# Quantised attention, top-two low-rank experts, grouped-query attention, experts again

A Trainium2 kernel in Tile, and a series of changes to it. Each change is traced through the code, then its result is given.

The kernel runs attention with quantised weights over two 512-row sequences, then a top-two low-rank expert layer, a second grouped-query attention and the expert layer again. The second attention is a loop of 102 steps over 32 pairs: `maxima` finds score maxima, `maxima_in` moves them into `qs`, `probabilities` follows six steps behind with transposed scores and `Exp`, and `weighted_b` calls queued in `due` multiply by the padded values in `vpads`. A generator named `side` is advanced by `pace` units a step and threads projections, `output_b` and expert matmuls between them, while `quotients` advances each pending `divided` once a step. Inside the loop `tc.manual_schedule` fixes the PE instructions of each step in traced order. Data dependencies between engines carry semaphores, and each pool hands out its slots by tag in the order of first writes.

## The inputs

The reference program's inputs, by name, type and shape:

~~~text
L0_attn_a_hidden_states: float32 [2, 512, 512]
L0_attn_a_q_codes: int32 [512, 4096]
L0_attn_a_q_scales: float32 [4, 4096]
L0_attn_a_k_codes: int32 [512, 1024]
L0_attn_a_k_scales: float32 [4, 1024]
L0_attn_a_v_codes: int32 [512, 1024]
L0_attn_a_v_scales: float32 [4, 1024]
L0_attn_a_o_codes: int32 [4096, 512]
L0_attn_a_o_scales: float32 [32, 512]
L0_attn_b_Wq: float32 [512, 512]
L0_attn_b_Wk: float32 [512, 128]
L0_attn_b_Wv: float32 [512, 128]
L0_attn_b_Wo: float32 [512, 512]
L0_ffn_gate_w: float32 [8, 512]
L0_ffn_lora_A: float32 [8, 64, 512]
L0_ffn_lora_B: float32 [8, 512, 64]
~~~

## The kernel

This version passes the check below.

~~~python
from contextlib import ExitStack
import numpy as np
import concourse.bass as bass
import concourse.tile as tile
from concourse import mybir
from concourse.bass import ts
from concourse.masks import make_causal_mask, make_identity
from concourse._compat import with_exitstack
F32 = mybir.dt.float32
I32 = mybir.dt.int32
F32R = mybir.dt.float32r
AF = mybir.ActivationFunctionType
ALU = mybir.AluOpType
AX = mybir.AxisListType
PSUM = bass.MemoryType.PSUM
P = 128
B, S, DM = 2, 512, 512
NT = S // P
NC = DM // P
A_NH, A_NKV, A_HD = 32, 8, 128
A_G = A_NH // A_NKV
U = 512
B_NH, B_NKV, B_HD = 32, 8, 16
B_G = B_NH // B_NKV
STRIP = 32
NE, RANK = 8, 64
EPS = 1e-5
MASK = -1e30
@with_exitstack
def kernel_body(
    ctx: ExitStack,
    tc: tile.TileContext,
    x_in: bass.AP,
    q_codes: bass.AP,
    q_scales: bass.AP,
    k_codes: bass.AP,
    k_scales: bass.AP,
    v_codes: bass.AP,
    v_scales: bass.AP,
    o_codes: bass.AP,
    o_scales: bass.AP,
    wq_b: bass.AP,
    wkv_b: bass.AP,
    wo_b: bass.AP,
    gate_w: bass.AP,
    lora_a: bass.AP,
    lora_b: bass.AP,
    rope_a: bass.AP,
    rope_b: bass.AP,
    out: bass.AP,
):
    nc = tc.nc
    const = ctx.enter_context(tc.tile_pool(name="const", bufs=1))
    big = ctx.enter_context(tc.tile_pool(name="big", bufs=2))
    small = ctx.enter_context(tc.tile_pool(name="small", bufs=4))
    x = {}
    def load_x(which, b, pool, tag):
        xb = pool.tile([P, NT, DM], F32, tag=tag, name=f"x_{which}_{b}")
        for t in range(NT):
            nc.sync.dma_start(xb[:, t, :], x_in[b, ts(t, P), :])
            x[b, t] = xb[:, t, :]
    ident = const.tile([P, P], F32, tag="ident", name="ident")
    make_identity(nc, ident)
    mask = const.tile([P, P], F32, tag="mask", name="mask")
    make_causal_mask(nc, mask, MASK)
    tri = const.tile([P, S], F32, tag="tri", name="tri")
    nc.gpsimd.memset(tri[:, : S - P], 0.0)
    nc.gpsimd.tensor_copy(tri[:, S - P :], mask)
    eps = const.tile([P, 1], F32, tag="eps", name="eps")
    nc.gpsimd.memset(eps, EPS)
    root = const.tile([P, 1], F32, tag="root", name="root")
    nc.scalar.activation(root, eps, AF.Sqrt)
    order = const.tile([P, NE], F32, tag="order", name="order")
    for e in range(NE):
        nc.gpsimd.memset(order[:, e : e + 1], float(NE - e))
    def norm_transposed(b, which, pool, tag, take=None):
        var = small.tile([P, NT, 2], F32, tag="mv", name=f"mv_{which}_{b}")
        for t in range(NT):
            st = small.tile([P, 6], F32, tag="st", name=f"st_{which}_{b}_{t}")
            nc.vector.bn_stats(st, x[b, t])
            nc.vector.bn_aggr(var[:, t, :], st)
        std = small.tile([P, NT], F32, tag="std", name=f"std_{which}_{b}")
        nc.scalar.activation(std, var[:, :, 1], AF.Sqrt, bias=eps)
        rstd = small.tile([P, NT], F32, tag="rstd", name=f"rstd_{which}_{b}")
        nc.vector.reciprocal(rstd, std)
        xT = None if take else xtp.tile([P, NC, S], F32, tag="xnT", name=f"xnT_{which}_{b}")
        for t in range(NT):
            xn = x[b, t] if take else lnp.tile([P, DM], F32, tag="xn", name=f"xn_{which}_{b}_{t}")
            nc.vector.tensor_scalar(
                xn, x[b, t], var[:, t, 0:1], rstd[:, t : t + 1], ALU.subtract, ALU.mult
            )
            pt = pool.tile([P, NC, P], F32, tag=tag, name=f"pxT_{which}_{b}_{t}")
            for c in range(NC):
                nc.tensor.transpose(pt[:, c, :], xn[:, ts(c, P)], ident)
            if take:
                take(t, pt)
            else:
                nc.scalar.copy(xT[:, :, ts(t, P)], pt)
        return xT
    homes, banks, lora = {}, [], {}
    def place(kind, shape, name):
        if kind == "bank":
            pool, tag = banks[0]
            banks.append(banks.pop(0))
        else:
            pool, tag = homes[kind]
        return pool.tile(shape, F32, tag=tag, name=name)
    gw = const.tile([P, NC, STRIP], F32, tag="gw", name="gw")
    nc.gpsimd.memset(gw, 0.0)
    fold = const.tile([P, NE], F32, tag="fold", name="fold")
    nc.vector.tensor_reduce(
        fold, ident.rearrange("p (c e) -> p e c", e=STRIP)[:, :NE, :], AX.X, ALU.add
    )
    gate = ctx.enter_context(tc.tile_pool(name="gate", bufs=1))
    def load_lora(pool, tags):
        for k, src in (("a", lora_a), ("b", lora_b)):
            if k in tags:
                lora[k] = pool.tile([P, NC, DM], F32, tag=tags[k], name=f"lora_{k}")
                nc.sync.dma_start(lora[k], src.rearrange("(c p) n -> p c n", p=P))
    def halves(src, hi, lo):
        nc.scalar.copy(hi, src)
        nc.vector.tensor_tensor(lo, src, hi.bitcast(F32), ALU.subtract)
    MM = 0.9
    def norm_parts(b, which):
        var = small.tile([P, NT, 2], F32, tag="mv", name=f"mv_{which}_{b}")
        for t in range(NT):
            st = small.tile([P, 6], F32, tag="st", name=f"st_{which}_{b}_{t}")
            nc.vector.bn_stats(st, x[b, t])
            nc.vector.bn_aggr(var[:, t, :], st)
        std = small.tile([P, NT], F32, tag="std", name=f"std_{which}_{b}")
        nc.scalar.activation(std, var[:, :, 1], AF.Sqrt, bias=eps)
        rstd = small.tile([P, NT], F32, tag="rstd", name=f"rstd_{which}_{b}")
        nc.vector.reciprocal(rstd, std)
        yield 7.0
        xT = place("xT", [P, NC, S], f"xnT_{which}_{b}")
        for t in range(NT):
            xn = place("xn", [P, DM], f"xn_{which}_{b}_{t}")
            nc.vector.tensor_scalar(
                xn, x[b, t], var[:, t, 0:1], rstd[:, t : t + 1], ALU.subtract, ALU.mult
            )
            pt = place("bank", [P, NC, P], f"pxT_{which}_{b}_{t}")
            for c in range(NC):
                nc.tensor.transpose(pt[:, c, :], xn[:, ts(c, P)], ident)
            nc.scalar.copy(xT[:, :, ts(t, P)], pt)
            yield MM
        return xT
    def experts(b, which, store):
        xT = yield from norm_parts(b, which)
        nm = f"{which}_{b}"
        def st(tag, n=1):
            return gate.tile([P, NT, n], F32, tag=tag, name=f"{tag}_{nm}")
        def each(a):
            return a.to_broadcast([P, NT, NE])
        pg = place("bank", [P, S], f"pg_{nm}")
        for c in range(NC):
            nc.tensor.matmul(pg[ts(c, STRIP)], gw[:, c, :], xT[:, c, :], start=True, stop=True)
        shares = place("xn", [P, S], f"shares_{nm}")
        nc.scalar.copy(shares, pg)
        yield MM
        hT = place("hT", [P, NC, S], f"hT_{nm}")
        def ranks(er):
            ph = place("bank", [P, S], f"ph_{nm}_{er}")
            for c in range(NC):
                nc.tensor.matmul(
                    ph, lora["a"][:, c, ts(er, P)], xT[:, c, :], start=(c == 0), stop=(c == NC - 1)
                )
                if c == NC - 1:
                    nc.scalar.copy(hT[:, er, :], ph)
                yield MM
        yield from ranks(0)
        lg = place("bank", [P, NT, NE], f"lg_{nm}")
        for t in range(NT):
            nc.tensor.matmul(lg[:, t, :], shares[:, ts(t, P)], fold, start=True, stop=True)
        mx, pr, den, rden = st("gmx"), st("gp", NE), st("gden"), st("grden")
        nc.vector.tensor_reduce(mx, lg, AX.X, ALU.max)
        nc.vector.tensor_tensor(pr, lg, each(mx), ALU.subtract)
        nc.scalar.activation(pr, pr, AF.Exp)
        nc.vector.tensor_reduce(den, pr, AX.X, ALU.add)
        nc.vector.reciprocal(rden, den)
        nc.vector.tensor_tensor(pr, pr, each(rden), ALU.mult)
        yield MM
        best, hot = [], []
        left = pr
        for n in range(2):
            m, key, km, oh = st(f"m{n}"), st(f"key{n}", NE), st(f"km{n}"), st(f"oh{n}", NE)
            nc.vector.tensor_reduce(m, left, AX.X, ALU.max)
            nc.vector.tensor_tensor(key, left, each(m), ALU.is_equal)
            nc.vector.tensor_tensor(
                key, key, order.unsqueeze(1).to_broadcast([P, NT, NE]), ALU.mult
            )
            nc.vector.tensor_reduce(km, key, AX.X, ALU.max)
            nc.vector.tensor_tensor(oh, key, each(km), ALU.is_equal)
            best.append(m)
            hot.append(oh)
            if n == 0:
                left = st("left", NE)
                nc.vector.scalar_tensor_tensor(left, oh, -2.0, pr, ALU.mult, ALU.add)
        tot, rtot, w = st("tot"), st("rtot"), st("gw", NE)
        nc.vector.tensor_tensor(tot, best[0], best[1], ALU.add)
        nc.vector.reciprocal(rtot, tot)
        nc.vector.tensor_tensor(w, hot[0], hot[1], ALU.add)
        nc.vector.tensor_tensor(w, w, pr, ALU.mult)
        nc.vector.tensor_tensor(w, w, each(rtot), ALU.mult)
        for er in range(1, NC):
            yield from ranks(er)
        for t in range(NT):
            we = place("we", [P, NE, RANK], f"we_{nm}_{t}")
            nc.gpsimd.tensor_copy(we, w[:, t, :].unsqueeze(2).to_broadcast([P, NE, RANK]))
            wef = we.rearrange("p e r -> p (e r)")
            tp = place("bank", [P, NC, P], f"wT_{nm}_{t}")
            for er in range(NC):
                nc.tensor.transpose(tp[:, er, :], wef[:, ts(er, P)], ident)
            part = hT[:, :, ts(t, P)]
            nc.vector.tensor_tensor(part, part, tp, ALU.mult)
            yield MM
        for t in range(NT):
            py = place("bank", [P, DM], f"py_{nm}_{t}")
            for c in range(NC):
                nc.tensor.matmul(
                    py, hT[:, c, ts(t, P)], lora["b"][:, c, :], start=(c == 0), stop=(c == NC - 1)
                )
                if c == NC - 1:
                    nc.vector.tensor_tensor(x[b, t], x[b, t], py, ALU.add)
                    if store:
                        nc.sync.dma_start(out[b, ts(t, P), :], x[b, t])
                yield MM
    with ExitStack() as actx:
        xp = actx.enter_context(tc.tile_pool(name="xa", bufs=1))
        kvp = actx.enter_context(tc.tile_pool(name="kv", bufs=4))
        tabs = actx.enter_context(tc.tile_pool(name="tabs", bufs=1))
        rp = actx.enter_context(tc.tile_pool(name="rope", bufs=2))
        qtp = actx.enter_context(tc.tile_pool(name="qT", bufs=4))
        pp = actx.enter_context(tc.tile_pool(name="p", bufs=2))
        ptp = actx.enter_context(tc.tile_pool(name="pT", bufs=2))
        atp = actx.enter_context(tc.tile_pool(name="attnT", bufs=2))
        accp = actx.enter_context(tc.tile_pool(name="acc", bufs=1))
        wkvp = actx.enter_context(tc.tile_pool(name="wkv", bufs=2))
        wpool = actx.enter_context(tc.tile_pool(name="w", bufs=4))
        ps_tp = actx.enter_context(tc.tile_pool(name="ps_tp", bufs=2, space=PSUM))
        ps_o = actx.enter_context(tc.tile_pool(name="ps_o", bufs=2, space=PSUM))
        ps_mm = actx.enter_context(tc.tile_pool(name="ps_mm", bufs=2, space=PSUM))
        ps_sc = actx.enter_context(tc.tile_pool(name="ps_sc", bufs=2, space=PSUM))
        def own_scales(scales, rows, what):
            sc = rp.tile([P, P], F32, tag="own", name=f"rows_{what}")
            nc.sync.dma_start(sc[:rows], scales.rearrange("u (r d) -> (u r) d", d=P))
            tp = ps_o.tile([P, P], F32, tag="o", name=f"ps_s_{what}")
            nc.tensor.transpose(tp[:, :rows], sc[:rows], ident[:rows, :rows])
            own = tabs.tile([P, P], F32, tag=f"s{what}", name=f"s_{what}")
            nc.vector.tensor_copy(own[:, :rows], tp[:, :rows])
            return own
        def whole(codes, u, what, pool=wpool, gpsimd=False):
            cd = big.tile([P, NC * U], I32, tag="big", name=f"codes_{what}_{u}")
            nc.sync.dma_start(cd, codes[u])
            w = pool.tile([P, NC, U], F32R, tag="w", name=f"w_{what}_{u}")
            wf = w.rearrange("p c n -> p (c n)")
            if gpsimd:
                nc.gpsimd.tensor_scalar(wf, cd, -8.0, 1.0, ALU.add, ALU.mult)
            else:
                nc.scalar.activation(wf, cd, AF.Copy, bias=-8.0)
            return w
        wkv, xh, xl, own = {}, {}, {}, {}
        load_x("a", 0, ptp, "pT")
        own["k"] = own_scales(k_scales, 2 * 4 * NC, "k")
        wkv["k"] = whole(k_codes, 0, "k", wkvp, gpsimd=True)
        own["q"] = own_scales(q_scales, 8 * 4 * NC, "q")
        wq = {0: whole(q_codes, 0, "q")}
        load_x("a", 1, ptp, "pT")
        def two_parts(b):
            xh[b] = xp.tile([P, NC, S], F32R, tag=f"xh{b}", name=f"xh_{b}")
            xl[b] = xp.tile([P, NC, S], F32R, tag=f"xl{b}", name=f"xl_{b}")
            norm_transposed(
                b, "a", ps_tp, "tp",
                lambda t, pt: halves(pt, xh[b][:, :, ts(t, P)], xl[b][:, :, ts(t, P)]),
            )
        two_parts(0)
        tab = tabs.tile([P, 2, S], F32, tag="tab", name="tab")
        nc.sync.dma_start(tab, rope_a)
        own["v"] = own_scales(v_scales, 2 * 4 * NC, "v")
        wkv["v"] = whole(v_codes, 0, "v", wkvp, gpsimd=True)
        two_parts(1)
        so = own_scales(o_scales, A_NH * NC, "o")
        acc = {b: accp.tile([P, NC, S], F32, tag=f"acc{b}", name=f"acc_{b}") for b in range(B)}
        def projected(kind, w, u, h, b, nm):
            r = rp.tile([P, S], F32, tag=f"r{kind}", name=f"r_{nm}")
            for c in range(NC):
                ps = ps_mm.tile([P, S], F32, tag="mm", name=f"ps_{nm}_{c}")
                nc.tensor.matmul(ps, w[:, c, ts(h, A_HD)], xh[b][:, c, :], start=True, stop=False)
                nc.tensor.matmul(ps, w[:, c, ts(h, A_HD)], xl[b][:, c, :], start=False, stop=True)
                n = (u * NC + c) * 4 + h
                s = own[kind][:, n : n + 1]
                if c == 0:
                    nc.scalar.activation(r, ps, AF.Copy, scale=s)
                else:
                    nc.vector.scalar_tensor_tensor(r, ps, s, r, ALU.mult, ALU.add)
                yield
            return r
        def rotated(dst, kind, w, u, h, b, nm):
            r = yield from projected(kind, w, u, h, b, nm)
            rs = rp.tile([P, S], F32, tag=f"rs{kind}", name=f"rs_{nm}")
            nc.vector.tensor_tensor(rs[0:64], r[64:128], tab[64:128, 1, :], ALU.mult)
            nc.vector.tensor_tensor(rs[64:128], r[0:64], tab[0:64, 1, :], ALU.mult)
            nc.gpsimd.tensor_tensor(r, r, tab[:, 0, :], ALU.mult)
            nc.gpsimd.tensor_tensor(dst, r, rs, ALU.add)
            yield
        def values_of(dst, w, u, h, b, nm):
            r = yield from projected("v", w, u, h, b, nm)
            tp = ps_tp.tile([P, NT, P], F32, tag="tp", name=f"tp_{nm}")
            for t in range(NT):
                nc.tensor.transpose(tp[:, t, :], r[:, ts(t, P)], ident)
            nc.scalar.copy(dst, tp)
            yield
        def softmaxed(prs, qT, kT, nm):
            for i in range(NT):
                n = (i + 1) * P
                if i % 2 == 0:
                    den = small.tile([P, 2], F32, tag="den", name=f"den_{nm}_{i}")
                sc = ps_sc.tile([P, S], F32, tag="sc", name=f"sc_{nm}_{i}")
                nc.tensor.matmul(sc[:, :n], qT[:, ts(i, P)], kT[:, :n], start=True, stop=True)
                nmx = small.tile([P, 1], F32, tag="nmx", name=f"nmx_{nm}_{i}")
                nc.vector.tensor_tensor_reduce(
                    sc[:, :n], sc[:, :n], tri[:, S - n :], -(A_HD**-0.5), 3e38,
                    ALU.add, ALU.min, nmx,
                )
                pr = pp.tile([P, n], F32, tag=f"p{i}", name=f"p_{nm}_{i}")
                nc.scalar.activation(
                    pr, sc[:, :n], AF.Exp, bias=nmx, scale=-1.0,
                    accum_out=den[:, i % 2 : i % 2 + 1],
                )
                prs.append(pr)
                if i % 2:
                    rden = small.tile([P, 2], F32, tag="rden", name=f"rden_{nm}_{i}")
                    nc.vector.reciprocal(rden, den)
                    for j in (i - 1, i):
                        nc.gpsimd.tensor_scalar(
                            prs[j], prs[j], rden[:, j % 2 : j % 2 + 1], 1.0, ALU.mult, ALU.mult
                        )
                yield
        def weighted(ah, al, prs, v, nm):
            pT = ptp.tile([P, NT, S], F32, tag="pT", name=f"pT_{nm}")
            for i in range(NT):
                tp = ps_tp.tile([P, NT, P], F32, tag="tp", name=f"tp_{nm}_{i}")
                for j in range(i + 1):
                    nc.tensor.transpose(tp[:, j, :], prs[i][:, ts(j, P)], ident)
                nc.scalar.copy(pT[:, 0 : i + 1, ts(i, P)], tp[:, 0 : i + 1, :])
                yield
            av = ps_tp.tile([P, S], F32, tag="tp", name=f"av_{nm}")
            for j in range(NT):
                nc.tensor.matmul(
                    av[:, j * P :], v[:, j, :], pT[:, j, j * P :], start=(j == 0), stop=(j == NT - 1)
                )
            halves(av, ah, al)
            yield
        def output(w, h, head, b, ah, al, nm):
            for n in range(NC):
                ps = ps_o.tile([P, S], F32, tag="o", name=f"ps_o_{nm}_{n}")
                nc.tensor.matmul(ps, w[:, h, ts(n, P)], ah, start=True, stop=False)
                nc.tensor.matmul(ps, w[:, h, ts(n, P)], al, start=False, stop=True)
                s, to = so[:, head * NC + n : head * NC + n + 1], acc[b][:, n, :]
                if head == 0:
                    nc.scalar.activation(to, ps, AF.Copy, scale=s)
                elif n == 0:
                    part = rp.tile([P, S], F32, tag="part", name=f"part_{nm}")
                    nc.scalar.activation(part, ps, AF.Copy, scale=s)
                    nc.gpsimd.tensor_tensor(to, to, part, ALU.add)
                else:
                    nc.vector.scalar_tensor_tensor(to, ps, s, to, ALU.mult, ALU.add)
                yield
        def in_turn(*stages):
            stages = list(stages)
            while stages:
                stages = [st for st in stages if next(st, stages) is not stages]
        def added(b):
            for t in range(NT):
                tp = place("bank", [P, NC, P], f"px_{b}_{t}")
                for n in range(NC):
                    nc.tensor.transpose(tp[:, n, :], acc[b][:, n, ts(t, P)], ident)
                nc.vector.tensor_tensor(
                    x[b, t], x[b, t], tp.rearrange("p n f -> p (n f)"), ALU.add
                )
                yield
        def paired(stage):
            for _ in range(4):
                next(stage, None)
                next(stage, None)
                yield
        kTs, vs = {}, {}
        def keys_values(g):
            u, h = divmod(g, 4)
            if g == 4:
                wkv["k"] = whole(k_codes, u, "k", wkvp)
                wkv["v"] = whole(v_codes, u, "v", wkvp)
            for b in range(B):
                kTs[g, b] = kvp.tile([P, S], F32, tag="kT", name=f"kT_{g}_{b}")
                vs[g, b] = kvp.tile([P, NT, P], F32, tag="v", name=f"v_{g}_{b}")
                yield from rotated(kTs[g, b], "k", wkv["k"], u, h, b, f"k_{g}_{b}")
                yield from values_of(vs[g, b], wkv["v"], u, h, b, f"v_{g}_{b}")
        def chain(*stages):
            for stage in stages:
                yield from stage
        def some(stage, n):
            for _ in range(n):
                next(stage, None)
                yield
        more = keys_values(0)
        in_turn(some(more, 5))
        units = [(g, b, h) for g in range(A_NKV) for b in range(B) for h in range(A_G)]
        wo, qTs, prs, ats = {}, {}, {}, {}
        for n in range(len(units) + 4):
            turn = []
            def at(lag):
                if 0 <= n - lag < len(units):
                    g, b, h = units[n - lag]
                    return (g, b, h, f"{g}_{b}_{h}")
            if at(3):
                g, b, h, nm = at(3)
                ats[g, b, h] = [
                    atp.tile([P, S], F32R, tag=f"a{k}", name=f"a{k}_{nm}") for k in "hl"
                ]
                turn.append(weighted(*ats[g, b, h], prs.pop((g, b, h)), vs[g, b], nm))
            if at(0):
                g, b, h, nm = at(0)
                if (b, h) == (0, 0):
                    if g:
                        wq[g] = whole(q_codes, g, "q")
                    wo[g] = whole(o_codes, g, "o")
                    after = keys_values(g + 1) if g + 1 < A_NKV else iter(())
                    more = chain(more, after)
                qTs[g, b, h] = qtp.tile([P, S], F32, tag="qT", name=f"qT_{nm}")
                turn.append(rotated(qTs[g, b, h], "q", wq[g], g, h, b, f"q_{nm}"))
            if at(4):
                g, b, h, nm = at(4)
                turn.append(output(wo[g], h, g * A_G + h, b, *ats.pop((g, b, h)), nm))
            if at(2):
                g, b, h, nm = at(2)
                prs[g, b, h] = []
                turn.append(softmaxed(prs[g, b, h], qTs.pop((g, b, h)), kTs[g, b], nm))
            turn.append(some(more, 3 + (units[min(n, 63)][0] == 0)))
            if n == 60:
                nc.sync.dma_start(gw[:, :, :NE], gate_w)
                load_lora(wkvp, {"a": "w", "b": "w"})
                for b in range(B):
                    load_x("r", b, big, "big")
                homes.update(xT=(wpool, "w"), hT=(wpool, "w"), xn=(rp, "rq"), we=(rp, "rsq"))
                banks[:] = [(ps_mm, "mm"), (ps_sc, "sc")]
                early = chain(added(0), experts(0, "f1", False))
            if n >= 64:
                turn.append(paired(early))
            in_turn(*turn)
        in_turn(added(1), early)
    xtp = ctx.enter_context(tc.tile_pool(name="xnT", bufs=2))
    w2 = ctx.enter_context(tc.tile_pool(name="w2", bufs=1))
    load_lora(w2, {"a": "la"})
    wq2 = w2.tile([P, NC, DM], F32, tag="wq2", name="wq2")
    nc.sync.dma_start(wq2, wq_b.rearrange("(c p) n -> p c n", p=P))
    wkv2 = w2.tile([P, NC, 256], F32, tag="wkv2", name="wkv2")
    nc.sync.dma_start(wkv2, wkv_b.rearrange("(c p) n -> p c n", p=P))
    tabb = w2.tile([P, NT, 4, B_HD], F32, tag="tabb", name="tabb")
    nc.sync.dma_start(tabb, rope_b)
    load_lora(w2, {"b": "lb"})
    wo2 = w2.tile([P, NC, DM], F32, tag="wo2", name="wo2")
    for sp in range(4):
        for par in range(2):
            at = sp * STRIP + par * B_HD
            for kh in range(2):
                nc.sync.dma_start(
                    wo2[at : at + B_HD, 2 * kh : 2 * kh + 2, :],
                    wo_b.rearrange("(k s g r d) n -> k s r d g n", k=2, s=4, g=2, r=2)[kh, sp, par],
                )
    HALF = P // 2
    NQ = 4
    qs = [w2.tile([P, 2, S], F32, tag=f"qs{n}", name=f"qs_{n}") for n in range(NQ)]
    ks = [w2.tile([P, 4, S], F32, tag=f"ks{n}", name=f"ks_{n}") for n in range(2)]
    vpads = [
        w2.tile([P, NT, 2, 4, STRIP], F32, tag=f"vpad{n}", name=f"vpad_{n}") for n in range(B)
    ]
    for pad in (*ks, *qs, *vpads):
        nc.gpsimd.memset(pad, 0.0)
    for pad in ks:
        for sp in range(4):
            at = (1 - sp % 2) * HALF
            nc.gpsimd.memset(pad[at : at + 2, sp, :], -1.0)
    for pad in vpads:
        for t in range(NT):
            for kh in range(2):
                nc.gpsimd.memset(pad[:, t, kh, :, B_HD : B_HD + 1], 1.0)
    temps = ctx.enter_context(tc.tile_pool(name="temps", bufs=4))
    wep = ctx.enter_context(tc.tile_pool(name="we", bufs=2))
    bp = ctx.enter_context(tc.tile_pool(name="b", bufs=1))
    hp = ctx.enter_context(tc.tile_pool(name="hT", bufs=1))
    hlp = ctx.enter_context(tc.tile_pool(name="hl", bufs=2))
    ptp = ctx.enter_context(tc.tile_pool(name="pT2", bufs=6))
    ps_x = ctx.enter_context(tc.tile_pool(name="ps_x", bufs=5, space=PSUM))
    ps_n = ctx.enter_context(tc.tile_pool(name="ps_n", bufs=1, space=PSUM))
    ps_f = ctx.enter_context(tc.tile_pool(name="ps_f", bufs=2, space=PSUM))
    homes.update(xT=(xtp, "xnT"), xn=(temps, "t"), hT=(hp, "hT"), we=(wep, "we"))
    ALONE, BESIDE = [(ps_x, "x")], [(ps_f, "f")]
    banks[:] = ALONE
    def rope_heads(ps, nh, t, first, nm):
        hd = B_HD // 2
        src = ps.rearrange("p (h d) -> p h d", d=B_HD)
        rc = temps.tile([P, B_NH, B_HD], F32, tag="t", name=f"rc_{nm}")
        rs = temps.tile([P, B_NH, B_HD], F32, tag="t", name=f"rs_{nm}")
        cos, sin = tabb[:, t, first : first + 1, :], tabb[:, t, first + 1 : first + 2, :]
        nc.vector.tensor_tensor(rc[:, :nh], src, cos.to_broadcast([P, nh, B_HD]), ALU.mult)
        for to, of in ((0, hd), (hd, 0)):
            nc.vector.tensor_tensor(
                rs[:, :nh, to : to + hd],
                src[:, :, of : of + hd],
                sin[:, :, to : to + hd].to_broadcast([P, nh, hd]),
                ALU.mult,
            )
        nc.gpsimd.tensor_tensor(rc[:, :nh], rc[:, :nh], rs[:, :nh], ALU.add)
        return rc.rearrange("p h d -> p (h d)")
    qTs, khls = {}, {}
    def projections(b):
        xT = yield from norm_parts(b, "b")
        v = vpads[b]
        khl = khls[b] = bp.tile([P, 2, S], F32R, tag="khl", name=f"khl_{b}")
        def keys_turned(t, rk):
            tp = place("bank", [P, P], f"tpk_{b}_{t}")
            nc.tensor.transpose(tp, rk[:, :P], ident)
            halves(tp, khl[:, 0, ts(t, P)], khl[:, 1, ts(t, P)])
        old = None
        for t in range(NT):
            nm = f"b_{b}_{t}"
            pkv = place("bank", [P, DM], f"pkv_{nm}")
            for c in range(NC):
                nc.tensor.matmul(
                    pkv[:, :256], xT[:, c, ts(t, P)], wkv2[:, c, :], start=(c == 0), stop=(c == NC - 1)
                )
                if c == 1:
                    yield MM
            rk = rope_heads(pkv[:, 0:128], B_NKV, t, 0, f"k{nm}")
            for kh in range(2):
                nc.scalar.copy(
                    v[:, t, kh, :, :B_HD],
                    pkv[:, 128 + kh * 64 : 192 + kh * 64].rearrange("p (s d) -> p s d", d=B_HD),
                )
            if old:
                keys_turned(*old)
            old = t, rk
            yield MM
        qT = qTs[b] = bp.tile([P, NC, S], F32, tag=f"qT{b}", name=f"qT_{b}")
        def queries_turned(t, rq):
            tp = place("bank", [P, NC, P], f"tpq_{b}_{t}")
            for c in range(NC):
                nc.tensor.transpose(tp[:, c, :], rq[:, ts(c, P)], ident)
            nc.scalar.copy(qT[:, :, ts(t, P)], tp)
        for t in range(NT):
            nm = f"b_{b}_{t}"
            pq = place("bank", [P, DM], f"pq_{nm}")
            for c in range(NC):
                nc.tensor.matmul(
                    pq, xT[:, c, ts(t, P)], wq2[:, c, :], start=(c == 0), stop=(c == NC - 1)
                )
                if c == 0 and t == 0:
                    keys_turned(*old)
                if c == NC - 1:
                    rq = rope_heads(pq, B_NH, t, 2, f"q{nm}")
                yield MM
            if t:
                queries_turned(*old)
                yield 0.5
            old = t, rq
        yield 3 * MM
        queries_turned(*old)
    pairs = [
        (b, kh, g, pr) for b in range(B) for kh in range(2) for g in range(B_G) for pr in range(2)
    ]
    STEPS, LEAD, HELD = 3, 6, 1
    hls, mms, nums, oNs, pTs = {}, {}, {}, {}, {}
    dens = {}
    def keys_in(b, kh):
        for sp in range(4):
            for n in range(4):
                at, of = (sp % 2) * HALF + n * B_HD, (kh * 4 + sp) * B_HD
                nc.sync.dma_start(
                    ks[kh][at : at + B_HD, sp, :], khls[b][of : of + B_HD, n // 2, :].bitcast(F32)
                )
    def queries_halved(p):
        b, kh, g, _ = pairs[p]
        hl = hlp.tile([P, 2, S], F32R, tag="hl", name=f"hl_{p}")
        halves(qTs[b][:, kh * 2 + g // 2, :], hl[:, 0, :], hl[:, 1, :])
        for n in range(4):
            hls[p + n] = hl
    def queries_in(p):
        _, _, g, pr = pairs[p]
        hl = hls.pop(p)
        for h in range(2):
            of = ((g % 2) * 4 + pr * 2 + h) * B_HD
            for n in range(4):
                at = h * HALF + n * B_HD
                nc.sync.dma_start(
                    qs[p % NQ][at : at + B_HD, h, :], hl[of : of + B_HD, n % 2, :].bitcast(F32)
                )
    def maxima():
        for p, (b, kh, g, pr) in enumerate(pairs):
            q, k = qs[p % NQ].bitcast(F32R), ks[kh].bitcast(F32R)
            top = small.tile([P, NT, 2], F32, tag="top", name=f"top_{p}")
            for tiles in ((0, 1), (3,), (2,)):
                sc = [
                    ps_x.tile([P, S], F32, tag="x", name=f"sc_b_{p}_{tiles[0]}_{h}")
                    for h in range(2)
                ]
                parts, at = [], 0
                for i in tiles:
                    n = (i + 1) * P
                    parts += [(i, n, h, sc[h][:, at : at + n]) for h in range(2)]
                    at += n
                for i, n, h, part in parts:
                    rows = ts(h, HALF)
                    nc.tensor.matmul(
                        part, q[rows, h, ts(i, P)], k[rows, pr * 2 + h, :n], start=True, stop=True
                    )
                for i, n, h, part in parts:
                    nc.vector.tensor_tensor_reduce(
                        part, part, tri[:, S - n :], 1.0, -3e38, ALU.add, ALU.max,
                        top[:, i, h : h + 1],
                    )
                if tiles == (2,):
                    mm = mms[p] = small.tile([P, NT, 2, 2], F32R, tag="mm", name=f"mm_{p}")
                    nc.vector.tensor_copy(mm[:, :, :, 0], top)
                    nc.vector.tensor_tensor(
                        mm[:, :, :, 1], top, mm[:, :, :, 0].bitcast(F32), ALU.subtract
                    )
                yield
    def maxima_in(p):
        mm = mms.pop(p).bitcast(F32).rearrange("p t h n -> p t (h n)")
        tp = ps_f.tile([P, S], F32, tag="f", name=f"tpm_{p}")
        for t in range(NT):
            nc.tensor.transpose(tp[:4, ts(t, P)], mm[:, t, :], ident)
        rows = temps.tile([P, S], F32, tag="t", name=f"mrow_{p}")
        nc.scalar.copy(rows[:4], tp[:4])
        for h in range(2):
            at = (1 - h) * HALF
            nc.sync.dma_start(qs[p % NQ][at : at + 2, h, :], rows[2 * h : 2 * h + 2, :])
    due = []
    def probabilities():
        for p, (b, kh, g, pr) in enumerate(pairs):
            q, k = qs[p % NQ].bitcast(F32R), ks[kh].bitcast(F32R)
            for tiles in ((0,), (1,), (3, 2)):
                wide = sum(S - j * P for j in tiles)
                for h in range(2):
                    sp = pr * 2 + h
                    st = ps_x.tile([P, S], F32, tag="x", name=f"st_b_{p}_{tiles[0]}_{h}")
                    pT = ptp.tile(
                        [P, wide], F32, tag=f"pT{wide}", name=f"pT_b_{p}_{tiles[0]}_{h}",
                        bufs=6 if wide == S else 10,
                    )
                    at = 0
                    for j in tiles:
                        n = S - j * P
                        nc.tensor.matmul(
                            st[:, at : at + n], k[:, sp, ts(j, P)], q[:, h, j * P :],
                            start=True, stop=True,
                        )
                        pTs[b, kh, g, j, sp] = pT[:, at : at + n]
                        at += n
                    nc.scalar.activation(pT, st[:, :wide], AF.Exp)
                    diag = pT[:, : len(tiles) * P].rearrange("p (m n) -> p m n", n=P)
                    nc.gpsimd.affine_select(
                        diag, diag, [[0, len(tiles)], [1, P]], ALU.is_ge, 0.0,
                        base=0, channel_multiplier=-1,
                    )
                if pr == 1:
                    for j in sorted(tiles):
                        pT4 = [pTs.pop((b, kh, g, j, n)) for n in range(4)]
                        due.append(lambda a=(b, kh, g, j, pT4): weighted_b(*a))
                yield
    def weighted_b(b, kh, g, j, pT):
        first, last = j == 0, j == NT - 1
        if first:
            nums[b, kh, g] = ps_n.tile([P, S], F32, tag="num", name=f"num_b_{b}_{kh}_{g}")
        for sp in range(4):
            nc.tensor.matmul(
                nums[b, kh, g][ts(sp, STRIP), j * P :], vpads[b][:, j, kh, sp, :], pT[sp],
                start=first, stop=last,
            )
        if not last:
            return
        c, par = kh * 2 + g // 2, g % 2
        if par == 0:
            got = oNs[b, c] = bp.tile([P, S], F32, tag="oN", name=f"oN_b_{b}_{c}", bufs=6)
        else:
            got = temps.tile([P, S], F32, tag="t", name=f"o1_b_{b}_{c}")
        nc.scalar.copy(got, nums.pop((b, kh, g)))
        if par == 0:
            dens[b, c] = bp.tile([P, S], F32, tag=f"dens{c % 2}", name=f"dens_b_{b}_{c}")
            nc.gpsimd.memset(dens[b, c], 1.0)
        for sp in range(4):
            at = sp * STRIP
            nc.sync.dma_start(
                dens[b, c][at + par : at + par + 1, :], got[at + B_HD : at + B_HD + 1, :]
            )
        if par == 1:
            for sp in range(4):
                at = sp * STRIP
                nc.sync.dma_start(oNs[b, c][at + B_HD : at + STRIP, :], got[at : at + B_HD, :])
            quotients.append(divided(b, c))
    quotients = []
    def divided(b, c):
        for _ in range(2):
            yield MM
        rden = temps.tile([P, S], F32, tag="t", name=f"rden_b_{b}_{c}")
        for n in range(2):
            part = ts(n, S // 2)
            nc.vector.reciprocal(rden[:, part], dens[b, c][:, part])
            yield MM
        rb = temps.tile([P, S], F32, tag="t", name=f"rb_b_{b}_{c}")
        nc.vector.stream_shuffle(rb, rden, [par for par in range(2) for _ in range(B_HD)])
        yield MM
        nc.vector.tensor_tensor(oNs[b, c], oNs[b, c], rb, ALU.mult)
    def output_b(b, cs):
        for i in range(NT):
            po = place("bank", [P, DM], f"po_{b}_{i}_{cs[0]}")
            for c in cs:
                nc.tensor.matmul(
                    po, oNs[b, c][:, ts(i, P)], wo2[:, c, :], start=(c == cs[0]), stop=(c == cs[-1])
                )
                if c == cs[-1]:
                    nc.vector.tensor_tensor(x[b, i], x[b, i], po, ALU.add)
                yield MM
    def run(*stages):
        stages = list(stages)
        while stages:
            stages = [st for st in stages if next(st, stages) is not stages]
    def chain(*stages):
        for st in stages:
            yield from st
    def parts(stage, n):
        for _ in range(n):
            next(stage, None)
    later, now = experts(1, "f1", False), projections(0)
    parts(later, 6)
    while next(now, None) is not None:
        parts(now, 1)
        parts(later, 1)
    for kh in range(2):
        keys_in(0, kh)
    queries_halved(0)
    for p in range(2):
        queries_in(p)
    ms, ps = maxima(), probabilities()
    total = len(pairs) * STEPS
    half = total // 2
    banks[:] = BESIDE
    side = chain(later, projections(1))
    pace, left, col = 0.95, 0.0, 0.0
    for step in range(total + LEAD):
        with tc.manual_schedule(engines={mybir.EngineType.PE}):
            if step == half - 8:
                run(side)
                keys_in(1, 0)
                side = iter(())
            if step == half + 2:
                side = output_b(0, (0, 1))
                pace, left = 0.8, 0.0
            if step == half + LEAD + 4:
                side = chain(side, output_b(0, (2,)))
                keys_in(1, 1)
            if step == half + LEAD + 10:
                side = chain(side, output_b(0, (3,)), experts(0, "f2", True))
                pace, left = 1.0, 0.0
            if step == total:
                side = chain(output_b(1, (0, 1)), side)
                pace, left = 1.4, 0.0
            quotients[:] = [q for q in quotients if next(q, None) is not None]
            p, at = divmod(step + STEPS, STEPS)
            if at == 0 and p + 1 < len(pairs) and p + 1 >= 2:
                if (p + 1) % 4 == 0:
                    queries_halved(p + 1)
            if at == 0 and 2 <= p < len(pairs):
                queries_in(p)
            p, at = divmod(step - 4, STEPS)
            if at == 0 and 0 <= p < len(pairs):
                maxima_in(p)
            if LEAD <= step:
                next(ps)
            if step < total:
                next(ms)
            col += 2 / 3
            while col >= 1:
                col -= 1
                if len(due) > HELD:
                    due.pop(0)()
            left += pace
            while left > 0:
                got = next(side, None)
                if got is None:
                    left = 0.0
                else:
                    left -= got
    banks[:] = ALONE
    while due:
        due.pop(0)()
    run(*quotients)
    parts(side, 6)
    run(output_b(1, (2, 3)))
    run(side, experts(1, "f2", True))
def _rope_a():
    f4 = np.float32
    inv = (f4(1.0) / f4(10000.0) ** (np.arange(0, A_HD, 2, dtype=f4) / f4(A_HD))).astype(f4)
    f = np.arange(S, dtype=f4)[:, None] * inv[None, :]
    cos, sin = np.cos(f.astype(np.float64)).T, np.sin(f.astype(np.float64)).T
    c, s = np.concatenate([cos, cos]), np.concatenate([sin, -sin])
    return np.ascontiguousarray(np.stack([c, s], axis=1).astype(f4))
def _rope_b():
    f4 = np.float32
    theta, factor, hi, lo, length = f4(500000.0), f4(32.0), f4(4.0), f4(1.0), f4(1024.0)
    idx = np.arange(0, B_HD, 2, dtype=f4) / f4(B_HD)
    freq = (f4(1.0 / (2.0 * np.pi)) * theta ** (-idx)).astype(f4)
    low, high = f4(1.0 / 1024.0), f4(4.0 / 1024.0)
    scaled = np.where(freq < low, freq / factor, freq)
    smooth = np.clip((length * freq - lo) / (hi - lo), f4(0.0), f4(1.0))
    mid = (f4(1.0) - smooth) * (freq / factor) + smooth * freq
    freq = np.where((freq >= low) & (freq <= high), mid, scaled).astype(f4)
    phase = (f4(2.0 * np.pi) * np.arange(S, dtype=f4))[:, None] * freq[None, :]
    cos, sin = np.cos(phase.astype(np.float64)), np.sin(phase.astype(np.float64))
    c, s = np.concatenate([cos, cos], axis=1), np.concatenate([-sin, sin], axis=1)
    scale = B_HD**-0.5
    tab = np.stack([c, s, c * scale, s * scale], axis=1).astype(f4)
    return np.ascontiguousarray(tab.reshape(NT, P, 4, B_HD).transpose(1, 0, 2, 3))
def _codes_in(codes, split):
    a = codes.reshape(NC, P, -1, U)
    if split:
        a = a.reshape(NC, P, -1, 4, A_HD // 2, 2).swapaxes(4, 5)
    return a.reshape(NC, P, -1, U).transpose(2, 1, 0, 3).reshape(-1, P, NC * U)
def _scales_in(scales, split):
    a = scales
    if split:
        a = a.reshape(NC, -1, 4, A_HD // 2, 2).swapaxes(3, 4)
    return a.reshape(NC, -1, U).transpose(1, 0, 2).reshape(-1, NC * U)
def kernel(**inputs):
    import concourse.bacc as _bacc
    from concourse.bass_utils import run_bass_kernel_spmd as _run
    a = {name: np.asarray(v) for name, v in inputs.items()}
    pa, pb, pf = "L0_attn_a_", "L0_attn_b_", "L0_ffn_"
    laid = {"x": a[pa + "hidden_states"]}
    for w in "qkv":
        laid[w + "_codes"] = _codes_in(a[f"{pa}{w}_codes"], w != "v")
        laid[w + "_scales"] = _scales_in(a[f"{pa}{w}_scales"], w != "v")
    laid["o_codes"] = (
        a[pa + "o_codes"].reshape(A_NKV, A_G, P, DM).transpose(0, 2, 1, 3).reshape(A_NKV, P, A_G * DM)
    )
    laid["o_scales"] = a[pa + "o_scales"].reshape(A_NKV, A_G * DM)
    laid["wq_b"] = (
        a[pb + "Wq"].reshape(DM, 2, 4, B_G, B_HD).transpose(0, 1, 3, 2, 4).reshape(DM, DM)
    )
    laid["wkv_b"] = np.concatenate([a[pb + "Wk"], a[pb + "Wv"]], axis=1)
    laid["wo_b"] = a[pb + "Wo"]
    laid["gate_w"] = a[pf + "gate_w"].reshape(NE, NC, P).transpose(2, 1, 0)
    laid["lora_a"] = a[pf + "lora_A"].reshape(NE * RANK, DM).T
    laid["lora_b"] = a[pf + "lora_B"].transpose(0, 2, 1).reshape(NE * RANK, DM)
    laid["rope_a"] = _rope_a()
    laid["rope_b"] = _rope_b()
    nc = _bacc.Bacc("TRN2", target_bir_lowering=False, num_devices=1)
    arrays, args = {}, []
    for name, v in laid.items():
        v = np.ascontiguousarray(v)
        arrays[f"in_{name}_dram"] = v
        args.append(
            nc.dram_tensor(
                f"in_{name}_dram", v.shape, mybir.dt.from_np(v.dtype), kind="ExternalInput"
            ).ap()
        )
    args.append(nc.dram_tensor("out_0_dram", (B, S, DM), F32, kind="ExternalOutput").ap())
    with tile.TileContext(nc) as tc:
        kernel_body(tc, *args)
    r = _run(nc, [arrays], core_ids=[0])
    return r.results[0]["out_0_dram"]
~~~

## The check

Each version is built for the chip and then run in the instruction-level simulator with its race detector on. The run must end, and the outputs must be finite and agree with the reference within bounds. A version can fail by a data race (a PSUM bank conflict among them), a semaphore race, a deadlock, NaN or inf, wrong values, a read of memory that it has not written, or a refusal by the build. The simulator fills memory that was never written with NaN and refuses most reads of bytes that still belong to an earlier tile. Tile gives a tile its slot at its first write; tiles of one tag take their slots in the order in which the code first writes them, while other ready work may be reordered; a deadlock over slots is found when the kernel is built.

## Change 1, to the kernel above

~~~diff
--- before.py
+++ after.py
@@ -483,7 +483,7 @@
         for t in range(NT):
             for kh in range(2):
                 nc.gpsimd.memset(pad[:, t, kh, :, B_HD : B_HD + 1], 1.0)
-    temps = ctx.enter_context(tc.tile_pool(name="temps", bufs=4))
+    temps = ctx.enter_context(tc.tile_pool(name="temps", bufs=3))
     wep = ctx.enter_context(tc.tile_pool(name="we", bufs=2))
     bp = ctx.enter_context(tc.tile_pool(name="b", bufs=1))
     hp = ctx.enter_context(tc.tile_pool(name="hT", bufs=1))
@@ -498,7 +498,7 @@
     def rope_heads(ps, nh, t, first, nm):
         hd = B_HD // 2
         src = ps.rearrange("p (h d) -> p h d", d=B_HD)
-        rc = temps.tile([P, B_NH, B_HD], F32, tag="t", name=f"rc_{nm}")
+        rc = temps.tile([P, B_NH, B_HD], F32, tag="rc", name=f"rc_{nm}", bufs=2)
         rs = temps.tile([P, B_NH, B_HD], F32, tag="t", name=f"rs_{nm}")
         cos, sin = tabb[:, t, first : first + 1, :], tabb[:, t, first + 1 : first + 2, :]
         nc.vector.tensor_tensor(rc[:, :nh], src, cos.to_broadcast([P, nh, B_HD]), ALU.mult)
@@ -626,10 +626,10 @@
                 yield
     def maxima_in(p):
         mm = mms.pop(p).bitcast(F32).rearrange("p t h n -> p t (h n)")
-        tp = ps_f.tile([P, S], F32, tag="f", name=f"tpm_{p}")
+        tp = ps_x.tile([P, S], F32, tag="x", name=f"tpm_{p}")
         for t in range(NT):
             nc.tensor.transpose(tp[:4, ts(t, P)], mm[:, t, :], ident)
-        rows = temps.tile([P, S], F32, tag="t", name=f"mrow_{p}")
+        rows = temps.tile([P, S], F32, tag="rows", name=f"mrow_{p}", bufs=1)
         nc.scalar.copy(rows[:4], tp[:4])
         for h in range(2):
             at = (1 - h) * HALF
@@ -645,7 +645,7 @@
                     st = ps_x.tile([P, S], F32, tag="x", name=f"st_b_{p}_{tiles[0]}_{h}")
                     pT = ptp.tile(
                         [P, wide], F32, tag=f"pT{wide}", name=f"pT_b_{p}_{tiles[0]}_{h}",
-                        bufs=6 if wide == S else 10,
+                        bufs=6 if wide == S else 8,
                     )
                     at = 0
                     for j in tiles:
@@ -697,7 +697,7 @@
                 at = sp * STRIP
                 nc.sync.dma_start(oNs[b, c][at + B_HD : at + STRIP, :], got[at : at + B_HD, :])
             quotients.append(divided(b, c))
-    quotients = []
+    quotients, ready = [], set()
     def divided(b, c):
         for _ in range(2):
             yield MM
@@ -710,7 +710,9 @@
         nc.vector.stream_shuffle(rb, rden, [par for par in range(2) for _ in range(B_HD)])
         yield MM
         nc.vector.tensor_tensor(oNs[b, c], oNs[b, c], rb, ALU.mult)
+        ready.add((b, c))
     def output_b(b, cs):
+        assert all((b, c) in ready for c in cs)
         for i in range(NT):
             po = place("bank", [P, DM], f"po_{b}_{i}_{cs[0]}")
             for c in cs:
@@ -740,28 +742,27 @@
     queries_halved(0)
     for p in range(2):
         queries_in(p)
+    parts(later, 7)
     ms, ps = maxima(), probabilities()
     total = len(pairs) * STEPS
     half = total // 2
     banks[:] = BESIDE
     side = chain(later, projections(1))
-    pace, left, col = 0.95, 0.0, 0.0
+    pace, left, col = 1.2, 0.0, 0.0
     for step in range(total + LEAD):
         with tc.manual_schedule(engines={mybir.EngineType.PE}):
-            if step == half - 8:
+            if step == half - STEPS * 2:
                 run(side)
                 keys_in(1, 0)
-                side = iter(())
-            if step == half + 2:
                 side = output_b(0, (0, 1))
-                pace, left = 0.8, 0.0
-            if step == half + LEAD + 4:
+                pace, left = 0.7, 0.0
+            if step == half + LEAD:
                 side = chain(side, output_b(0, (2,)))
                 keys_in(1, 1)
             if step == half + LEAD + 10:
                 side = chain(side, output_b(0, (3,)), experts(0, "f2", True))
-                pace, left = 1.0, 0.0
-            if step == total:
+                pace, left = 0.9, 0.0
+            if step == total - 8:
                 side = chain(output_b(1, (0, 1)), side)
                 pace, left = 1.4, 0.0
             quotients[:] = [q for q in quotients if next(q, None) is not None]
~~~

This change splits the `temps` tags, moves `tpm` into `ps_x`, gives the narrower `pT` tag eight slots, retimes the side work and asserts `ready` in `output_b`. Two things are to be checked: whether every `pT384` slot is released by a `weighted_b` that the PE order can reach, and whether `divided` has been traced to its end for every `oNs` tile before `output_b` starts on it.

Two consecutive pairs, `pr` 0 and 1, form a group of six `probabilities` steps, 0 to 5. Steps 1, 2, 4 and 5 each write two `pT384` tiles. `due` gets `j` 0 in step 3, 1 in step 4, 2 and 3 in step 5. `col` rounds to just under 1 on every third step, so one call may leave on the first two steps of each pair, while `due` holds two. Hence `j` 1, 2 and 3 leave in steps 0, 1 and 3 of the next group. The first frees four slots for steps 1 and 2, the last frees four for steps 4 and 5. Each release precedes its taker in traced order, so eight slots suffice.

Counting groups q from 0, the `last` call comes at loop step 6q + 15, and `divided` ends on its sixth `next`, six steps later. For `b` 0 that is 27, 39, 51 and 63; `output_b` starts on those tiles no earlier than 42, 42, 54 and 64. For `b` 1, tiles 0 and 1 end at 75 and 87, before 88. Tile 2 ends at 99, and `run(*quotients)` ends tile 3 before `output_b(1, (2, 3))`. No `assert` fires. `tpm` is the first `ps_x` tile of its step and leaves by a copy into `rows`. Of the `t` tiles in the loop only `xn` and `shares` are released by PE work, each beside at most two others, so three slots suffice.

Verdict: it passes the check.

Result: the version passed the check.

## Change 2, on top of change 1

~~~diff
--- before.py
+++ after.py
@@ -467,9 +467,11 @@
                     wo_b.rearrange("(k s g r d) n -> k s r d g n", k=2, s=4, g=2, r=2)[kh, sp, par],
                 )
     HALF = P // 2
-    NQ = 4
+    NQ = 5
     qs = [w2.tile([P, 2, S], F32, tag=f"qs{n}", name=f"qs_{n}") for n in range(NQ)]
     ks = [w2.tile([P, 4, S], F32, tag=f"ks{n}", name=f"ks_{n}") for n in range(2)]
+    HM = HALF + 2
+    mmp = [w2.tile([P, NT, HM], F32R, tag=f"mm{n}", name=f"mm_{n}") for n in range(2)]
     vpads = [
         w2.tile([P, NT, 2, 4, STRIP], F32, tag=f"vpad{n}", name=f"vpad_{n}") for n in range(B)
     ]
~~~

This change raises `NQ` from four to five, adding a fifth `qs` tile, and declares two `mmp` tiles in `w2` that no other line uses. Two things are to be checked: whether the larger `w2` fits in each SBUF partition beside the other open pools, and whether every `qs[p % NQ]` is zeroed in full and indexed alike by `queries_in`, `maxima`, `maxima_in` and `probabilities`.

In the version it starts from, `w2` holds four 8 KiB weights, 4 KiB of `wkv2`, 1 KiB of `tabb`, 16 KiB each of `qs` and `ks`, and 8 KiB of `vpads`: 77 KiB per partition. A fifth `[P, 2, S]` tile adds 4 KiB. Each `mmp` tile has 4 × 66 four-byte elements, 1056 bytes, and its own tag, so the two add 2.06 KiB though nothing uses them. `w2` becomes 83.1 KiB.

Beside it stand `const` 3.6, `big` 16, `small` 1.25, `gate` 1.2, `xnT` 16, `temps` 12, `we` 4, `b` 36, `hT` 8 and `hl` 8 KiB, so 189.1 KiB in all. The Trainium skill's SBUF page gives about 208 KiB usable per partition, which leaves about 18.9. `pT2`, the last SBUF pool opened, needs six slots of 2 KiB and eight of 1.5 KiB, which is 24. Even the fifth `qs` alone would leave under 21.

The indexing is sound: `for pad in (*ks, *qs, *vpads)` zeroes every `qs` tile, and all four users take `p % NQ`. The build stops at `pT2` for want of space.

Verdict: the build refuses it.

Result: the version was refused by the build.

~~~text
ValueError: Not enough space for pool "pT2" with 24 kb per partition, max_allocated=0 in MemoryType.SB. There was 18.75 kb per partition left
  Pool allocated at kernel.py:493
  line 871, in kernel: kernel_body(tc, *args)
~~~

## Change 3, to the kernel above

~~~diff
--- before.py
+++ after.py
@@ -684,33 +684,36 @@
         else:
             got = temps.tile([P, S], F32, tag="t", name=f"o1_b_{b}_{c}")
         nc.scalar.copy(got, nums.pop((b, kh, g)))
-        if par == 0:
-            dens[b, c] = bp.tile([P, S], F32, tag=f"dens{c % 2}", name=f"dens_b_{b}_{c}")
-            nc.gpsimd.memset(dens[b, c], 1.0)
-        for sp in range(4):
-            at = sp * STRIP
-            nc.sync.dma_start(
-                dens[b, c][at + par : at + par + 1, :], got[at + B_HD : at + B_HD + 1, :]
-            )
+        row, pair = (c % 2) * 2 + par, (b, kh)
+        if row == 0:
+            dens[pair] = bp.tile([P, S], F32, tag=f"dens{kh}", name=f"dens_b_{b}_{kh}")
+            nc.gpsimd.memset(dens[pair], 1.0)
+        nc.sync.dma_start(dens[pair][row:P:STRIP, :], got[B_HD:P:STRIP, :])
         if par == 1:
             for sp in range(4):
                 at = sp * STRIP
                 nc.sync.dma_start(oNs[b, c][at + B_HD : at + STRIP, :], got[at : at + B_HD, :])
-            quotients.append(divided(b, c))
-    quotients = []
-    def divided(b, c):
+        if row == 3:
+            quotients.append(divided(b, kh))
+    quotients, ready = [], set()
+    def divided(b, kh):
         for _ in range(2):
             yield MM
-        rden = temps.tile([P, S], F32, tag="t", name=f"rden_b_{b}_{c}")
+        rden = temps.tile([P, S], F32, tag="t", name=f"rden_b_{b}_{kh}")
         for n in range(2):
             part = ts(n, S // 2)
-            nc.vector.reciprocal(rden[:, part], dens[b, c][:, part])
+            nc.vector.reciprocal(rden[:, part], dens[b, kh][:, part])
             yield MM
-        rb = temps.tile([P, S], F32, tag="t", name=f"rb_b_{b}_{c}")
-        nc.vector.stream_shuffle(rb, rden, [par for par in range(2) for _ in range(B_HD)])
-        yield MM
-        nc.vector.tensor_tensor(oNs[b, c], oNs[b, c], rb, ALU.mult)
+        for n in range(2):
+            c = kh * 2 + n
+            rb = temps.tile([P, S], F32, tag="t", name=f"rb_b_{b}_{c}")
+            nc.vector.stream_shuffle(rb, rden, [n * 2 + par for par in range(2) for _ in range(B_HD)])
+            yield MM
+            nc.vector.tensor_tensor(oNs[b, c], oNs[b, c], rb, ALU.mult)
+            ready.add((b, c))
     def output_b(b, cs):
+        while not all((b, c) in ready for c in cs):
+            yield MM
         for i in range(NT):
             po = place("bank", [P, DM], f"po_{b}_{i}_{cs[0]}")
             for c in cs:
~~~

This change gathers the denominators of two `oNs` tiles into one `dens` tile, divides both in one `divided`, and makes `output_b` wait on `ready`. Two things are to be checked: whether the `stream_shuffle` mask spreads each `dens` row over the matching half of `oNs`, and whether the four `temps` slots of tag `t` suffice while `rden` is held across both `rb` tiles.

`vpads` holds 1.0 in column `B_HD`, so row 16 of each 32-row strip of `got` is a denominator. `c % 2` is `g // 2` and `par` is `g % 2`, so `row` equals `g`, and the DMA puts group `g` on row `g` of all four strips; the memset leaves 1.0 elsewhere. In `oNs[b, c]`, strip rows 0 to 15 come from even `g` and 16 to 31 from odd `g`. The mask gives them sources `n * 2` and `n * 2 + 1`, where `n` is `c % 2`. Each half meets its own denominator.

The first `rb` is last read by a multiply traced before the second `rb`, so `divided` needs two slots at once. For `(0, 0)`, `rden` falls in step 36 and the `rb` tiles in 38 and 39. In step 36 `rden` stands beside `rc` of key tiles 2 and 3 and `rs` of tile 3: four tiles. Their releases are transposes in steps 36 and 37 and a gpsimd add, and `mrow_11` leaves by DMA; none reads `rden` or `rb`. In step 40 `run(side)` is traced before the multiply that reads the second `rb`; beside it stand `rc` of two query tiles and one `rs`, again four. In steps 60 to 63 `side` takes no `t` tile; in 84 to 87 it holds only `shares`, freed by the `lg` matmuls. Four slots suffice.

Verdict: it passes the check.

Result: the version passed the check.

## Change 4, to the kernel above

~~~diff
--- before.py
+++ after.py
@@ -645,7 +645,7 @@
                     st = ps_x.tile([P, S], F32, tag="x", name=f"st_b_{p}_{tiles[0]}_{h}")
                     pT = ptp.tile(
                         [P, wide], F32, tag=f"pT{wide}", name=f"pT_b_{p}_{tiles[0]}_{h}",
-                        bufs=6 if wide == S else 10,
+                        bufs=5 if wide == S else 8,
                     )
                     at = 0
                     for j in tiles:
~~~

This change lowers the `pT512` slots from six to five and the `pT384` slots from ten to eight. Two things are to be checked: whether the `weighted_b` for `j == 0` frees a `pT512` slot before the next group's second tile needs it, and whether the fixed PE order can reach the `weighted_b` calls held in `due` while `pT384` tiles wait for slots.

Two consecutive pairs, `pr` 0 and 1, make a group of six `probabilities` steps, 0 to 5. `tiles` is `(0,)` in steps 0 and 3, so a group writes four `pT512` tiles. Its `j == 0` call enters `due` in step 3. `col` rounds to just under 1 on every third step, so one call may leave on the first two steps of each pair, and only while `due` holds two. In step 4 `j == 1` stands behind `j == 0`, which leaves and releases all four tiles. The next group's first two are written two steps later, so five slots never fill.

Steps 1, 2, 4 and 5 each write two `pT384` tiles, eight in all. `j == 1` leaves in step 0 of the next group and frees four, which steps 1 and 2 take. `HELD` keeps `j == 3` until step 3, where the new `j == 0` joins it; it frees the four tiles it shares with `j == 2`, and steps 4 and 5 take those. Each `weighted_b` precedes, in traced order, the score matmuls whose `Exp` takes its slots, so PE reaches every call.

Verdict: it passes the check.

Result: the version passed the check.

## Change 5, on top of change 1

~~~diff
--- before.py
+++ after.py
@@ -498,7 +498,7 @@
     def rope_heads(ps, nh, t, first, nm):
         hd = B_HD // 2
         src = ps.rearrange("p (h d) -> p h d", d=B_HD)
-        rc = temps.tile([P, B_NH, B_HD], F32, tag="rc", name=f"rc_{nm}", bufs=2)
+        rc = temps.tile([P, B_NH, B_HD], F32, tag="t", name=f"rc_{nm}")
         rs = temps.tile([P, B_NH, B_HD], F32, tag="t", name=f"rs_{nm}")
         cos, sin = tabb[:, t, first : first + 1, :], tabb[:, t, first + 1 : first + 2, :]
         nc.vector.tensor_tensor(rc[:, :nh], src, cos.to_broadcast([P, nh, B_HD]), ALU.mult)
@@ -626,10 +626,10 @@
                 yield
     def maxima_in(p):
         mm = mms.pop(p).bitcast(F32).rearrange("p t h n -> p t (h n)")
-        tp = ps_x.tile([P, S], F32, tag="x", name=f"tpm_{p}")
+        tp = ps_f.tile([P, S], F32, tag="f", name=f"tpm_{p}")
         for t in range(NT):
             nc.tensor.transpose(tp[:4, ts(t, P)], mm[:, t, :], ident)
-        rows = temps.tile([P, S], F32, tag="rows", name=f"mrow_{p}", bufs=1)
+        rows = temps.tile([P, S], F32, tag="t", name=f"mrow_{p}")
         nc.scalar.copy(rows[:4], tp[:4])
         for h in range(2):
             at = (1 - h) * HALF
~~~

This change returns `rc` and `rows` to tag `t` of `temps`, which keeps three slots, and returns `tpm` from `ps_x` to `ps_f`. Two things are to be checked: whether three `t` slots serve `rc`, `rs`, `rows`, `rden`, `rb` and `o1` without a release waiting on later PE work, and whether the two `ps_f` slots serve `tpm` beside the tiles placed through `BESIDE`.

In `projections`, `queries_turned(*old)` for query tile 2 stands after `rope_heads` for tile 3, so `rc` of both tiles and `rs` of tile 3 need three `t` slots together. Thirteen yields of `later` remain at the loop's start. The work before tile 3's `rope_heads` costs 44.0 units, first passed by 1.2 × 37, in step 36; tile 2's ran in step 33. `divided(0, 1)` was queued in step 33, so `rden` is traced in step 36, ahead of `side`. The older `rs` and `rows` tiles leave, and `rc` of tile 2, `rden` and `rc` of tile 3 fill the tag. `rs` of tile 3 waits. `rden` is released only after the shuffle into `rb`, a `t` tile behind that `rs`.

In `ps_f`, `pq` of tile 3 stays until `rs` has been written from it. In step 37 `maxima_in(11)` takes the other slot; its copy into `rows` needs a `t` slot, again behind `rs`. The transposes of tile 2, the next in PE order to need one, get none. So `rs` needs the slot of `rc` of tile 2, that needs the transposes, they need the slot of `pq`, and `pq` needs `rs`. The circle closes and the build deadlocks.

Verdict: it deadlocks.

Result: the version deadlocked.

~~~text
DeadlockException: Deadlock detected!
Tile dens_b_1_0_10709 (needed by I-10710, InstMemset from kernel.py::689) is waiting for a slot of tag 'dens0' of pool 'b' (bufs=1); all of that tag's slots are held by dens_b_0_2_9849.
Tile dens_b_1_1_11135 (needed by I-11136, InstMemset from kernel.py::689) is waiting for a slot of tag 'dens1' of pool 'b' (bufs=1); all of that tag's slots are held by dens_b_0_3_10282.
Tile rs_qb_1_3_9740 (needed by I-9742, InstTensorTensor from kernel.py::506) is waiting for a slot of tag 't' of pool 'temps' (bufs=3); all of that tag's slots are held by rc_qb_1_2_9627, rc_qb_1_3_9739, rden_b_0_1_9703.
Tile tpq_1_2_9778 (needed by I-9779, InstMatmult from kernel.py::547) is waiting for a slot of tag 'f' of pool 'ps_f' (bufs=2); all of that tag's slots are held by pq_b_1_3_9672, tpm_11_9749.
[cut]
~~~

## Change 6, on top of change 3

~~~diff
--- before.py
+++ after.py
@@ -483,7 +483,7 @@
         for t in range(NT):
             for kh in range(2):
                 nc.gpsimd.memset(pad[:, t, kh, :, B_HD : B_HD + 1], 1.0)
-    temps = ctx.enter_context(tc.tile_pool(name="temps", bufs=4))
+    temps = ctx.enter_context(tc.tile_pool(name="temps", bufs=3))
     wep = ctx.enter_context(tc.tile_pool(name="we", bufs=2))
     bp = ctx.enter_context(tc.tile_pool(name="b", bufs=1))
     hp = ctx.enter_context(tc.tile_pool(name="hT", bufs=1))
@@ -498,7 +498,7 @@
     def rope_heads(ps, nh, t, first, nm):
         hd = B_HD // 2
         src = ps.rearrange("p (h d) -> p h d", d=B_HD)
-        rc = temps.tile([P, B_NH, B_HD], F32, tag="t", name=f"rc_{nm}")
+        rc = temps.tile([P, B_NH, B_HD], F32, tag="rc", name=f"rc_{nm}", bufs=2)
         rs = temps.tile([P, B_NH, B_HD], F32, tag="t", name=f"rs_{nm}")
         cos, sin = tabb[:, t, first : first + 1, :], tabb[:, t, first + 1 : first + 2, :]
         nc.vector.tensor_tensor(rc[:, :nh], src, cos.to_broadcast([P, nh, B_HD]), ALU.mult)
@@ -626,10 +626,10 @@
                 yield
     def maxima_in(p):
         mm = mms.pop(p).bitcast(F32).rearrange("p t h n -> p t (h n)")
-        tp = ps_f.tile([P, S], F32, tag="f", name=f"tpm_{p}")
+        tp = ps_x.tile([P, S], F32, tag="x", name=f"tpm_{p}")
         for t in range(NT):
             nc.tensor.transpose(tp[:4, ts(t, P)], mm[:, t, :], ident)
-        rows = temps.tile([P, S], F32, tag="t", name=f"mrow_{p}")
+        rows = temps.tile([P, S], F32, tag="rows", name=f"mrow_{p}", bufs=1)
         nc.scalar.copy(rows[:4], tp[:4])
         for h in range(2):
             at = (1 - h) * HALF
@@ -645,7 +645,7 @@
                     st = ps_x.tile([P, S], F32, tag="x", name=f"st_b_{p}_{tiles[0]}_{h}")
                     pT = ptp.tile(
                         [P, wide], F32, tag=f"pT{wide}", name=f"pT_b_{p}_{tiles[0]}_{h}",
-                        bufs=6 if wide == S else 10,
+                        bufs=6 if wide == S else 8,
                     )
                     at = 0
                     for j in tiles:
@@ -743,28 +743,27 @@
     queries_halved(0)
     for p in range(2):
         queries_in(p)
+    parts(later, 7)
     ms, ps = maxima(), probabilities()
     total = len(pairs) * STEPS
     half = total // 2
     banks[:] = BESIDE
     side = chain(later, projections(1))
-    pace, left, col = 0.95, 0.0, 0.0
+    pace, left, col = 1.2, 0.0, 0.0
     for step in range(total + LEAD):
         with tc.manual_schedule(engines={mybir.EngineType.PE}):
-            if step == half - 8:
+            if step == half - STEPS * 2:
                 run(side)
                 keys_in(1, 0)
-                side = iter(())
-            if step == half + 2:
                 side = output_b(0, (0, 1))
-                pace, left = 0.8, 0.0
-            if step == half + LEAD + 4:
+                pace, left = 0.7, 0.0
+            if step == half + LEAD:
                 side = chain(side, output_b(0, (2,)))
                 keys_in(1, 1)
             if step == half + LEAD + 10:
                 side = chain(side, output_b(0, (3,)), experts(0, "f2", True))
-                pace, left = 1.0, 0.0
-            if step == total:
+                pace, left = 0.9, 0.0
+            if step == total - 8:
                 side = chain(output_b(1, (0, 1)), side)
                 pace, left = 1.4, 0.0
             quotients[:] = [q for q in quotients if next(q, None) is not None]
~~~

This change splits the `temps` tags with three slots left for `t`, moves `tpm` into `ps_x`, gives `pT384` eight slots and retimes the side work. Two things are to be checked: whether three `t` slots suffice while `divided` holds `rden` across both `rb` tiles, and whether `output_b`, started earlier, is traced only after the `oNs` tiles it reads are in `ready`.

`divided` writes `rden`, then one `rb`, whose only reader, the multiply into `oNs[b, c]`, is traced before the second `rb`. It thus needs two `t` slots at once. `rc` and `rows` have tags of their own; `rs` leaves after the gpsimd add in `rope_heads`, and the odd-`par` `got` after its DMAs. For `(1, 0)`, `rden` comes in step 84 and the `rb` tiles in 86 and 87, while `experts(0, "f2", True)` keeps `shares` from step 82 to the `lg` matmuls of step 87. Those read neither `rden` nor `rb`. Three tiles meet three slots, and the second `rb` takes the slot that the first leaves.

`output_b` yields until `all((b, c) in ready for c in cs)`, so no `po` matmul is traced earlier. `divided` is queued at steps 33, 57 and 81 and adds its tiles on the sixth and seventh `next`: steps 39 and 40, 63 and 64, 87 and 88. Tiles 0 and 1 of `b` 0 are read from 42, tile 2 from 63, tile 3 from 67. At 88 the `quotients` line runs before `side`. `run(side)` at 42 holds no `output_b`, and `run(*quotients)` precedes `output_b(1, (2, 3))`, so every wait ends.

Verdict: it passes the check.

Result: the version passed the check.
